# A change to a kernel

A Trainium2 kernel in Tile for eight cores. Each change is traced through the code before it is run; then its result is given, and at the end why.

## The inputs

From the reference program:

~~~python
kernel_name = 'mk_decoder_preln_d1_seqx_r8_5bb291'
~~~

The reference program's inputs, by name, type and shape, before any split over the cores:

~~~text
x: bfloat16 [8, 256, 128]
ctx_1024: bfloat16 [8, 256, 128]
L0_attn_norm_w: bfloat16 [128]
L0_attn_Wq: bfloat16 [128, 1024]
L0_attn_Wkv: bfloat16 [128, 2048]
L0_attn_Wout: bfloat16 [1024, 128]
L0_attn_Wg: bfloat16 [128, 16]
L0_ffn_Wg: bfloat16 [128, 12]
L0_ffn_Wup: bfloat16 [12, 128, 512]
L0_ffn_bup: bfloat16 [12, 512]
L0_ffn_Wdown: bfloat16 [12, 512, 128]
L0_ffn_bdown: bfloat16 [12, 128]
~~~

## The kernel

This version passes the check below.

~~~python
import numpy as np
import ml_dtypes
from concourse import bass, mybir
F32 = mybir.dt.float32
BF16 = mybir.dt.bfloat16
ALU = mybir.AluOpType
ACT = mybir.ActivationFunctionType
AX = mybir.AxisListType
EPS_LN = 1e-5
EPS_RMS = float(np.finfo(np.float32).eps)
NEG = -1e30
def input_shard_spec():
    b = ("core_a", "core_b", "hbm")
    return {"x": (b, None, None), "ctx_1024": (b, None, None)}
def _swap(a):
    return a.reshape(a.shape[:-1] + (a.shape[-1] // 2, 2))[..., ::-1].reshape(a.shape)
def _tables():
    d, half = 8, 4
    base = (np.arange(0, d, 2) + 0.4 * d) / (1.4 * d)
    pos = np.arange(256)
    sc = base[None, :] ** (pos / 512.0)[:, None]
    inv = 1.0 / 10000.0 ** (np.arange(half) / half)
    th = pos[:, None] * inv[None, :]
    gam = 1.0 - np.exp(np.linspace(np.log(1 / 32.0), np.log(1 / 512.0), 16))
    gp = gam[None, :] ** pos[:, None]
    sign = np.tile([-1.0, 1.0], 4)
    def tab(s, g):
        c = np.repeat(np.cos(th) * s, 2, -1)[:, None, :] * g[:, :, None]
        n = (np.repeat(np.sin(th) * s, 2, -1) * sign)[:, None, :] * g[:, :, None]
        return c.reshape(256, 128), n.reshape(256, 128)
    kc, ks = tab(1.0 / sc, 1.0 / gp)
    qc, qs = tab(sc, gp)
    out = [t.reshape(2, 128, 128).transpose(1, 0, 2) for t in (kc, ks, qc, _swap(qs))]
    return np.stack(out, 1)
def _consts():
    i = np.arange(128)
    lo = i % 64
    hi = 64 + i % 64
    ident = np.eye(128)
    mask_r = np.where(i[None, :] <= i[:, None], 0.0, NEG)
    mask_c = mask_r.T
    tri = (i[:, None] <= i[None, :]).astype(np.float64)
    ones = np.ones((128, 128))
    sel = np.zeros((128, 4, 128))
    for h in range(4):
        sel[h, h, :] = -1.0
        sel[64 + h, h, :] = -1.0
    cols = [
        ident,
        ident[lo],
        ident[hi],
        mask_r[lo],
        mask_r[hi][:, 64:128],
        mask_c[lo][:, 0:64],
        mask_c[hi],
        tri,
        ones,
        sel.reshape(128, 512),
    ]
    return np.concatenate(cols, 1).astype(ml_dtypes.bfloat16), _tables().astype(ml_dtypes.bfloat16)
def kernel(tc, ins, outs):
    nc = tc.nc
    x_d, ctx_d = ins["x"], ins["ctx_1024"]
    out_d = outs[0]
    pack_np, tab_np = _consts()
    pack_d = nc.inline_tensor(pack_np, name="cpack")
    tab_d = nc.inline_tensor(tab_np.reshape(128, 1024), name="ctab")
    id_d = nc.inline_tensor(np.eye(128, dtype=np.float32), name="cident")
    s4_np = np.repeat(np.eye(4), 128, axis=1).astype(ml_dtypes.bfloat16)
    s4_d = nc.inline_tensor(s4_np, name="csel4")
    import contextlib
    with contextlib.ExitStack() as st:
        cp = st.enter_context(tc.tile_pool(name="cp", bufs=1))
        wk = st.enter_context(tc.tile_pool(name="wk", bufs=2))
        hp = st.enter_context(tc.tile_pool(name="hp", bufs=3))
        psA = st.enter_context(tc.tile_pool(name="psA", bufs=3, space=bass.MemoryType.PSUM))
        psO = st.enter_context(tc.tile_pool(name="psO", bufs=2, space=bass.MemoryType.PSUM))
        E = mybir.EngineType
        st.enter_context(tc.manual_schedule(engines={E.PE, E.Activation, E.DVE, E.Pool, E.SP}))
        def tl(shape, dt, name, pool=cp):
            return pool.tile(list(shape), dt, name=name)
        x_bf = tl([128, 2, 128], BF16, "x_bf")
        nc.sync.dma_start(out=x_bf[:], in_=x_d[0].rearrange("(t p) d -> p t d", p=128))
        wq = tl([128, 1024], BF16, "wq")
        wkv = tl([128, 2048], BF16, "wkv")
        nc.sync.dma_start(out=wq[:, 0:512], in_=ins["L0_attn_Wq"][:, 0:512])
        id32 = tl([128, 128], F32, "id32")
        nc.scalar.dma_start(out=id32[:], in_=id_d[:, :])
        nw = tl([128, 1], BF16, "nw")
        nc.scalar.dma_start(out=nw[:], in_=ins["L0_attn_norm_w"][:].unsqueeze(1))
        nc.scalar.preload_act_table_set("natural_log_exp_and_others")
        nc.sync.dma_start(out=wkv[:, 0:512], in_=ins["L0_attn_Wkv"][:, 0:512])
        pack = tl([128, 1536], BF16, "pack")
        nc.sync.dma_start(out=pack[:], in_=pack_d[:, :])
        ctx = tl([128, 2, 128], BF16, "ctx")
        nc.sync.dma_start(out=ctx[:], in_=ctx_d[0].rearrange("(t p) d -> p t d", p=128))
        tab = tl([128, 4, 2, 128], BF16, "tab")
        nc.sync.dma_start(out=tab[:, 0:2], in_=tab_d[:, 0:512].rearrange("p (a t d) -> p a t d", a=2, t=2))
        awg = tl([128, 16], BF16, "awg")
        nc.sync.dma_start(out=wkv[:, 1024:2048], in_=ins["L0_attn_Wkv"][:, 1024:2048])
        nc.sync.dma_start(out=awg[:], in_=ins["L0_attn_Wg"][:, :])
        nc.sync.dma_start(out=wq[:, 512:1024], in_=ins["L0_attn_Wq"][:, 512:1024])
        nc.sync.dma_start(out=wkv[:, 512:1024], in_=ins["L0_attn_Wkv"][:, 512:1024])
        nc.sync.dma_start(out=tab[:, 2:4], in_=tab_d[:, 512:1024].rearrange("p (a t d) -> p a t d", a=2, t=2))
        wo = tl([128, 8, 128], BF16, "wo")
        nc.sync.dma_start(out=wo[:], in_=ins["L0_attn_Wout"].rearrange("(c p) d -> p c d", p=128))
        fwg = tl([128, 12], BF16, "fwg")
        nc.sync.dma_start(out=fwg[:], in_=ins["L0_ffn_Wg"][:, :])
        zwarm = tl([128, 512], BF16, "zwarm")
        nc.vector.memset(zwarm[:], 0.0)
        bupr = tl([128, 128], BF16, "bupr")
        nc.gpsimd.memset(bupr[:], 0.0)
        bup4 = tl([128, 12, 128], BF16, "bup4")
        nc.gpsimd.memset(bup4[:], 0.0)
        sel4 = tl([128, 512], BF16, "sel4")
        nc.gpsimd.memset(sel4[:], 0.0)
        nc.sync.dma_start(out=bupr[0:48, :], in_=ins["L0_ffn_bup"].rearrange("e (c h) -> (e c) h", h=128))
        nc.sync.dma_start(out=bup4[0:4], in_=ins["L0_ffn_bup"].rearrange("e (c h) -> c e h", h=128))
        nc.sync.dma_start(out=sel4[0:4, :], in_=s4_d[:, :])
        bdn = tl([12, 128], BF16, "bdn")
        nc.sync.dma_start(out=bdn[:], in_=ins["L0_ffn_bdown"][:, :])
        wup = tl([128, 12, 512], BF16, "wup")
        wdn = tl([128, 12, 4, 128], BF16, "wdn")
        for g in range(3):
            es = slice(4 * g, 4 * g + 4)
            nc.sync.dma_start(out=wup[:, es, :], in_=ins["L0_ffn_Wup"][es].rearrange("e d h -> d e h"))
            nc.sync.dma_start(out=wdn[:, es, :, :], in_=ins["L0_ffn_Wdown"][es].rearrange("e (c p) d -> p e c d", p=128))
        ident = pack[:, 0:128]
        id_a, id_b = pack[:, 128:256], pack[:, 256:384]
        mr_a, mr_b = pack[:, 384:512], pack[:, 512:576]
        mc_a, mc_b = pack[:, 576:640], pack[:, 640:768]
        tri = pack[:, 768:896]
        ones = pack[:, 896:1024]
        sel = pack[:, 1024:1536].rearrange("p (h j) -> p h j", h=4)
        phalf = tl([128, 1], F32, "phalf")
        nc.gpsimd.memset(phalf[:], -0.5)
        va = tl([128, 2, 16, 65], BF16, "va")
        nc.gpsimd.memset(va[:, :, :, 64:65], 1.0)
        mxs = [tl([128, 2, 2, 64], BF16, f"mx{gg}") for gg in range(2)]
        for m in mxs:
            nc.gpsimd.memset(m[:], 0.0)
        def warm(n):
            wp = psA.tile([128, 2, 512], F32, name="warm", tag="A")
            for i in range(n):
                nc.tensor.matmul(wp[:, i % 2, :], zwarm[:, 0:128], zwarm[:], start=True, stop=True)
        warm(11)
        st6 = tl([128, 2, 6], F32, "st6")
        mv1 = tl([128, 2, 2], F32, "mv1")
        for t in range(2):
            nc.vector.bn_stats(out=st6[:, t, :], in_=x_bf[:, t, :])
        for t in range(2):
            nc.vector.bn_aggr(out=mv1[:, t, :], in_=st6[:, t, :])
        ve1 = tl([128, 2], F32, "ve1")
        nc.vector.tensor_scalar(ve1[:], mv1[:, :, 1], 1.0 + EPS_RMS, EPS_RMS * EPS_LN, ALU.mult, ALU.add)
        rs1 = tl([128, 2], F32, "rs1")
        nc.scalar.activation(rs1[:], ve1[:], ACT.Ln)
        nc.scalar.activation(rs1[:], rs1[:], ACT.Exp, scale=-0.5)
        xm = tl([128, 2, 128], F32, "xm")
        for t in range(2):
            nc.vector.tensor_scalar(xm[:, t, :], x_bf[:, t, :], mv1[:, t, 0:1], None, ALU.subtract)
        z1 = tl([128, 2, 128], F32, "z1")
        for t in range(2):
            nc.vector.tensor_scalar(z1[:, t, :], xm[:, t, :], rs1[:, t : t + 1], None, ALU.mult)
        zt_ps = psO.tile([128, 2, 128], F32, name="zt_ps", tag="O")
        for t in range(2):
            nc.tensor.transpose(zt_ps[:, t, :], z1[:, t, :], id32[:])
        zt = tl([128, 256], BF16, "zt")
        nc.vector.tensor_scalar(zt[:], zt_ps[:].rearrange("p t n -> p (t n)"), nw[:], None, ALU.mult)
        qt = tl([128, 8, 256], BF16, "qt")
        kt = tl([128, 8, 256], BF16, "kt")
        def proj(w, c4, dst, eng):
            p = psA.tile([128, 4, 256], F32, name="qk_ps", tag="A")
            for c in range(4):
                cc = c4 * 4 + c
                nc.tensor.matmul(p[:, c, :], w[:, cc * 128 : cc * 128 + 128], zt[:], start=True, stop=True)
            for b in range(2):
                o = dst[:, c4 * 4 + 2 * b : c4 * 4 + 2 * b + 2, :]
                if eng == "act":
                    nc.scalar.copy(o, p[:, 2 * b : 2 * b + 2, :])
                else:
                    nc.vector.tensor_copy(o, p[:, 2 * b : 2 * b + 2, :])
        def vproj(t, hf):
            p = psO.tile([128, 8, 64], F32, name="v_ps", tag="O")
            nc.tensor.matmul(
                p[:], zt[:, t * 128 : t * 128 + 128], wkv[:, 1024 + hf * 512 : 1536 + hf * 512], start=True, stop=True
            )
            nc.scalar.copy(va[:, t, hf * 8 : hf * 8 + 8, 0:64], p[:])
        ga = tl([128, 2, 16], F32, "ga")
        gc = tl([128, 2, 16], F32, "gc")
        def gate():
            g_ps = psO.tile([128, 2, 16], F32, name="g_ps", tag="O")
            for t in range(2):
                nc.tensor.matmul(g_ps[:, t, :], zt[:, t * 128 : t * 128 + 128], awg[:], start=True, stop=True)
            nc.vector.tensor_scalar(gc[:], g_ps[:], -80.0, None, ALU.max)
            nc.scalar.activation(ga[:], gc[:], ACT.Exp, scale=-1.0)
            nc.gpsimd.tensor_scalar(ga[:], ga[:], 1.0, None, ALU.add)
        kp = tl([128, 2, 128], BF16, "kp")
        kp2 = tl([128, 2, 128], BF16, "kp2")
        kv = tl([128, 2, 16, 8, 8], BF16, "kv")
        zz = tl([128, 2, 1024], BF16, "zz")
        wr = tl([128, 2, 16, 8, 8], BF16, "wr")
        wr2 = tl([128, 2, 16, 8, 8], BF16, "wr2")
        def ret_kv():
            nc.gpsimd.tensor_tensor(kp[:], ctx[:], tab[:, 0], ALU.mult)
            for t in range(2):
                nc.gpsimd.tensor_tensor(
                    kp2[:, t].rearrange("p (c two) -> p c two", two=2),
                    ctx[:, t].rearrange("p (c two) -> p c two", two=2)[:, :, ::-1],
                    tab[:, 1, t].rearrange("p (c two) -> p c two", two=2),
                    ALU.mult,
                )
            nc.gpsimd.tensor_tensor(kp[:], kp[:], kp2[:], ALU.add)
            for t in range(2):
                nc.gpsimd.tensor_tensor(
                    kv[:, t],
                    ctx[:, t].rearrange("p (h e) -> p h e", e=8).unsqueeze(3).to_broadcast([128, 16, 8, 8]),
                    kp[:, t].rearrange("p (h d) -> p h d", d=8).unsqueeze(2).to_broadcast([128, 16, 8, 8]),
                    ALU.mult,
                )
        def ret_z(t, hf):
            p = psO.tile([128, 512], F32, name="zz_ps", tag="O")
            sl = lambda tt: kv[:, tt].rearrange("p h e d -> p (h e d)")[:, hf * 512 : hf * 512 + 512]
            if t == 1:
                nc.tensor.matmul(p[:], ones, sl(0), start=True, stop=False)
            nc.tensor.matmul(p[:], tri, sl(t), start=(t == 0), stop=True)
            nc.scalar.copy(zz[:, t, hf * 512 : hf * 512 + 512], p[:])
        def ret_w(t):
            z4 = zz[:, t].rearrange("p (h e d) -> p h e d", h=16, e=8)
            qc = tab[:, 2, t].rearrange("p (h d) -> p h d", d=8).unsqueeze(2).to_broadcast([128, 16, 8, 8])
            nc.gpsimd.tensor_tensor(wr[:, t], z4, qc, ALU.mult)
            for par in range(2):
                z4s = zz[:, t].rearrange("p (h e dd two) -> p h e dd two", h=16, e=8, two=2)[:, :, :, :, 1 - par]
                qs = tab[:, 3, t].rearrange("p (h dd two) -> p h dd two", dd=4, two=2)[:, :, :, par]
                nc.gpsimd.tensor_tensor(
                    wr2[:, t].rearrange("p h e (dd two) -> p h e dd two", two=2)[:, :, :, :, par],
                    z4s,
                    qs.unsqueeze(2).to_broadcast([128, 16, 8, 4]),
                    ALU.mult,
                )
            nc.gpsimd.tensor_tensor(wr[:, t], wr[:, t], wr2[:, t], ALU.add)
        woa = tl([128, 8, 129], BF16, "woa")
        def wo_aug():
            wm = tl([128, 8], F32, "wm")
            nc.vector.tensor_reduce(wm[:], wo[:], AX.X, ALU.add)
            nc.vector.tensor_scalar(woa[:, :, 128], wm[:], 1.0 / 128, None, ALU.mult)
            nc.scalar.copy(woa[:, :, 0:128], wo[:])
        bup = tl([128, 48], F32, "bup")
        fwg32 = tl([128, 12], F32, "fwg32")
        def bup_t():
            bt_ps = psO.tile([128, 128], BF16, name="bt_ps", tag="O")
            nc.tensor.transpose(bt_ps[:], bupr[:], ident)
            nc.scalar.copy(bup[:], bt_ps[:, 0:48])
            nc.scalar.copy(fwg32[:], fwg[:])
        ot = tl([128, 8, 256], BF16, "ot")
        def rows(par):
            return slice(par * 64, par * 64 + 64)
        def q_of(h, t):
            return qt[rows(h % 2), h // 2, t * 128 : t * 128 + 128]
        def k_of(h, t):
            return kt[rows(h % 2), h // 2, t * 128 : t * 128 + 128]
        def mask_rows(dst, par):
            r = rows(par)
            nc.tensor.matmul(dst, id_a[r], mr_a[r], start=True, stop=False)
            nc.tensor.matmul(dst[:, 64:128], id_b[r], mr_b[r], start=False, stop=False)
        def mask_cols(dst, par):
            r = rows(par)
            nc.tensor.matmul(dst[:, 0:64], id_a[r], mc_a[r], start=False, stop=False)
            nc.tensor.matmul(dst, id_b[r], mc_b[r], start=False, stop=False)
        def s0_unit(gg):
            s0 = psA.tile([128, 2, 4, 128], F32, name="s0", tag="A")
            for i in range(4):
                for par in range(2):
                    mask_rows(s0[:, par, i, :], par)
                for par in range(2):
                    h = 8 * gg + 2 * i + par
                    nc.tensor.matmul(s0[:, par, i, :], q_of(h, 0), k_of(h, 0), start=False, stop=True)
            nc.vector.tensor_reduce(mxs[gg][:, 0, :, 0:4], s0[:], AX.X, ALU.max)
        def s1_unit(gg, a):
            s1 = psA.tile([128, 2, 2, 256], F32, name="s1", tag="A")
            for i2 in range(2):
                for par in range(2):
                    mask_rows(s1[:, par, i2, 128:256], par)
                for par in range(2):
                    h = 8 * gg + 4 * a + 2 * i2 + par
                    nc.tensor.matmul(s1[:, par, i2, 128:256], q_of(h, 1), k_of(h, 1), start=False, stop=True)
                for par in range(2):
                    h = 8 * gg + 4 * a + 2 * i2 + par
                    nc.tensor.matmul(s1[:, par, i2, 0:128], q_of(h, 1), k_of(h, 0), start=True, stop=True)
            nc.vector.tensor_reduce(mxs[gg][:, 1, :, 2 * a : 2 * a + 2], s1[:], AX.X, ALU.max)
        mts = {}
        def mt_unit(gg):
            mt_ps = psO.tile([128, 2, 128], F32, name="mt_ps", tag="O")
            for t in range(2):
                nc.tensor.matmul(mt_ps[:, t, :], mxs[gg][:, t].rearrange("p a c -> p (a c)"), ident, start=True, stop=True)
            mts[gg] = tl([128, 256], BF16, "mt", wk)
            nc.vector.tensor_copy(mts[gg][:], mt_ps[:].rearrange("p t n -> p (t n)"))
        p0s, p1s = {}, {}
        def t0_unit(gg, a):
            mt = mts[gg]
            t0 = psA.tile([128, 2, 2, 256], F32, name="t0", tag="A")
            for i2 in range(2):
                for par in range(2):
                    nc.tensor.matmul(t0[:, par, i2, :], sel[rows(par), 2 * a + i2, :], mt[rows(par), :], start=True, stop=False)
                for par in range(2):
                    mask_cols(t0[:, par, i2, 0:128], par)
                for par in range(2):
                    h = 8 * gg + 4 * a + 2 * i2 + par
                    nc.tensor.matmul(t0[:, par, i2, :], k_of(h, 0), qt[rows(par), h // 2, :], start=False, stop=True)
            p0 = tl([128, 2, 2, 256], BF16, f"p0{gg}{a}")
            nc.scalar.activation(p0[:], t0[:], ACT.Exp, scale=0.125)
            p0s[gg, a] = p0
        def t1_unit(gg):
            mt = mts[gg]
            t1 = psA.tile([128, 2, 4, 128], F32, name="t1", tag="A")
            for i in range(4):
                for par in range(2):
                    nc.tensor.matmul(t1[:, par, i, :], sel[rows(par), i, :], mt[rows(par), 128:256], start=True, stop=False)
                for par in range(2):
                    mask_cols(t1[:, par, i, :], par)
                for par in range(2):
                    h = 8 * gg + 2 * i + par
                    nc.tensor.matmul(t1[:, par, i, :], k_of(h, 1), q_of(h, 1), start=False, stop=True)
            p1 = tl([128, 2, 4, 128], BF16, f"p1{gg}")
            nc.scalar.activation(p1[:], t1[:], ACT.Exp, scale=0.125)
            p1s[gg] = p1
        ons = {}
        def pv_unit(gg, t):
            o = psA.tile([128, 2, 512], F32, name="o_ps", tag="A")
            o5 = o[:, :, 0:260].rearrange("p b (i d) -> p b i d", d=65)
            for b in range(2):
                for i in range(4):
                    h = 8 * gg + 4 * b + i
                    par, i2 = i % 2, i // 2
                    p0 = p0s[gg, b]
                    if t == 0:
                        nc.tensor.matmul(o5[:, b, i, :], p0[:, par, i2, 0:128], va[:, 0, h, :], start=True, stop=True)
                    else:
                        nc.tensor.matmul(o5[:, b, i, :], p0[:, par, i2, 128:256], va[:, 0, h, :], start=True, stop=False)
                        nc.tensor.matmul(o5[:, b, i, :], p1s[gg][:, par, 2 * b + i2, :], va[:, 1, h, :], start=False, stop=True)
            gr = tl([128, 2, 4], F32, "gr", wk)
            nc.vector.tensor_tensor(
                gr[:], o5[:, :, :, 64], ga[:, t, 8 * gg : 8 * gg + 8].rearrange("p (b i) -> p b i", b=2), ALU.mult
            )
            nc.vector.reciprocal(gr[:], gr[:])
            on = tl([128, 2, 4, 64], BF16, "on", wk)
            nc.vector.tensor_tensor(on[:], o5[:, :, :, 0:64], gr[:].unsqueeze(3).to_broadcast([128, 2, 4, 64]), ALU.mult)
            ons[gg, t] = on
        def ot_unit(gg, t):
            on = ons[gg, t]
            ot_ps = psO.tile([128, 4, 128], BF16, name="ot_ps", tag="O")
            for c in range(4):
                nc.tensor.transpose(
                    ot_ps[:, c, :], on[:].rearrange("p b i d -> p (b i d)")[:, c * 128 : c * 128 + 128], ident
                )
            nc.scalar.copy(ot[:, 4 * gg : 4 * gg + 4, t * 128 : t * 128 + 128], ot_ps[:])
        proj(wq[:], 0, qt, "act")
        proj(wkv[:, 0:1024], 0, kt, "dve")
        s1_unit(0, 0)
        s1_unit(0, 1)
        s0_unit(0)
        ret_kv()
        proj(wq[:], 1, qt, "act")
        proj(wkv[:, 0:1024], 1, kt, "act")
        vproj(0, 0)
        vproj(1, 0)
        mt_unit(0)
        t0_unit(0, 0)
        s1_unit(1, 0)
        t0_unit(0, 1)
        s1_unit(1, 1)
        t1_unit(0)
        s0_unit(1)
        gate()
        ret_z(0, 0)
        ret_z(0, 1)
        vproj(0, 1)
        vproj(1, 1)
        mt_unit(1)
        ret_w(0)
        t0_unit(1, 0)
        pv_unit(0, 0)
        t0_unit(1, 1)
        pv_unit(0, 1)
        t1_unit(1)
        nc.scalar.preload_act_table(ACT.Gelu)
        ret_z(1, 0)
        ret_z(1, 1)
        ret_w(1)
        ot_unit(0, 0)
        pv_unit(1, 0)
        wo_aug()
        ot_unit(0, 1)
        pv_unit(1, 1)
        mean2 = tl([128, 2], F32, "mean2")
        xc = tl([128, 2, 128], BF16, "xc")
        sq = tl([128, 2, 128], BF16, "sq")
        ss = tl([128, 2], F32, "ss")
        ve2 = tl([128, 2], F32, "ve2")
        rs2 = tl([128, 2], F32, "rs2")
        pr = tl([128, 2, 16, 8, 8], BF16, "pr")
        pr4 = tl([128, 2, 128, 4], BF16, "pr4")
        pr2 = tl([128, 2, 128, 2], BF16, "pr2")
        ro = tl([128, 2, 128], F32, "ro")
        x3 = tl([128, 2, 128], F32, "x3")
        st3 = tl([128, 2, 6], F32, "st3")
        mv3 = tl([128, 2, 2], F32, "mv3")
        ve3 = tl([128, 2], F32, "ve3")
        rs3 = tl([128, 2], F32, "rs3")
        z3 = tl([128, 2, 128], F32, "z3")
        z3t = tl([128, 2, 128], BF16, "z3t")
        z3f = tl([128, 2, 128], F32, "z3f")
        def yproj(t):
            y_ps = psO.tile([128, 129], F32, name="y_ps", tag="O")
            for c in range(8):
                nc.tensor.matmul(y_ps[:], ot[:, c, t * 128 : t * 128 + 128], woa[:, c, :], start=(c == 0), stop=(c == 7))
            ym = tl([128, 1], F32, "ym", wk)
            nc.vector.tensor_copy(ym[:], y_ps[:, 128:129])
            nc.vector.scalar_tensor_tensor(xc[:, t], y_ps[:, 0:128], ym[:], xm[:, t], ALU.subtract, ALU.add)
            nc.gpsimd.tensor_tensor(mean2[:, t : t + 1], ym[:], mv1[:, t, 0:1], ALU.add)
        def ln2(t):
            nc.scalar.activation(sq[:, t], xc[:, t], ACT.Square, accum_out=ss[:, t : t + 1])
            nc.gpsimd.tensor_scalar(ve2[:, t : t + 1], ss[:, t : t + 1], 1.0 / 128, EPS_LN, ALU.mult, ALU.add)
            nc.gpsimd.tensor_tensor(rs2[:, t : t + 1], ve2[:, t : t + 1], phalf[:], ALU.pow)
        def ret_out(t):
            nc.vector.tensor_tensor(
                pr[:, t],
                xc[:, t].rearrange("p (h d) -> p h d", d=8).unsqueeze(2).to_broadcast([128, 16, 8, 8]),
                wr[:, t],
                ALU.mult,
            )
            p8 = pr[:, t].rearrange("p h e d -> p (h e) d")
            nc.vector.tensor_tensor(pr4[:, t], p8[:, :, 0:4], p8[:, :, 4:8], ALU.add)
            nc.vector.tensor_tensor(pr2[:, t], pr4[:, t, :, 0:2], pr4[:, t, :, 2:4], ALU.add)
            nc.vector.tensor_tensor(ro[:, t], pr2[:, t, :, 0], pr2[:, t, :, 1], ALU.add)
            nc.vector.scalar_tensor_tensor(x3[:, t], ro[:, t], rs2[:, t : t + 1], xc[:, t], ALU.mult, ALU.add)
        def ln3(t):
            nc.vector.bn_stats(out=st3[:, t, :], in_=x3[:, t, :])
            nc.vector.bn_aggr(out=mv3[:, t, :], in_=st3[:, t, :])
            nc.gpsimd.tensor_scalar(ve3[:, t : t + 1], mv3[:, t, 1:2], 1.0, EPS_LN, ALU.mult, ALU.add)
            nc.gpsimd.tensor_tensor(rs3[:, t : t + 1], ve3[:, t : t + 1], phalf[:], ALU.pow)
        def z3_unit(t):
            nc.vector.tensor_scalar(z3[:, t, :], x3[:, t, :], mv3[:, t, 0:1], rs3[:, t : t + 1], ALU.subtract, ALU.mult)
            z3_ps = psO.tile([128, 128], F32, name="z3_ps", tag="O")
            nc.tensor.transpose(z3_ps[:], z3[:, t, :], id32[:])
            nc.scalar.copy(z3t[:, t], z3_ps[:])
            nc.vector.tensor_copy(z3f[:, t], z3_ps[:])
        cw = tl([128, 2, 12], F32, "cw")
        cwt = tl([12, 2, 128], BF16, "cwt")
        acc = tl([128, 2, 128], F32, "acc")
        def router_a(t):
            lg_ps = psO.tile([128, 12], F32, name="lg_ps", tag="O")
            nc.tensor.matmul(lg_ps[:], z3f[:, t], fwg32[:], start=True, stop=True)
            lg = tl([128, 12], F32, "lg", wk)
            nc.vector.tensor_copy(lg[:], lg_ps[:])
            v8 = tl([128, 8], F32, "v8", wk)
            nc.vector.max(v8[:], lg[:])
            th = tl([128, 12], F32, "th", wk)
            nc.vector.tensor_scalar(th[:], lg[:], v8[:, 0:1], None, ALU.subtract)
            nc.scalar.activation(th[:], th[:], ACT.Tanh, scale=0.5)
            nc.vector.memset(v8[:, 3:8], 3e38)
            lm = tl([128, 12], F32, "lm", wk)
            nc.vector.match_replace(out=lm[:], in_to_replace=v8[:], in_values=lg[:], imm_value=-3e38)
            return th, lm
        def router_b(t, th, lm):
            den = tl([128, 12], F32, "den", wk)
            nc.vector.tensor_scalar(den[:], th[:], -1.0, 1.0, ALU.mult, ALU.add)
            nc.vector.reciprocal(den[:], den[:])
            nc.vector.scalar_tensor_tensor(th[:], th[:], 1.0, den[:], ALU.add, ALU.mult)
            sm = tl([128, 1], F32, "sm", wk)
            nc.vector.scalar_tensor_tensor(lm[:], lm[:], -3e38, th[:], ALU.is_equal, ALU.mult, accum_out=sm[:])
            nc.vector.reciprocal(sm[:], sm[:])
            nc.vector.tensor_scalar(cw[:, t], lm[:], sm[:], None, ALU.mult)
            cwt_ps = psO.tile([12, 128], F32, name="cwt_ps", tag="O")
            nc.tensor.transpose(cwt_ps[:], cw[:, t], id32[:])
            nc.vector.tensor_copy(cwt[:, t], cwt_ps[:])
            bd_ps = psO.tile([128, 128], F32, name="bd_ps", tag="O")
            nc.tensor.matmul(bd_ps[:], cwt[:, t, :], bdn[:], start=True, stop=True)
            nc.vector.scalar_tensor_tensor(acc[:, t], bd_ps[:], mean2[:, t : t + 1], x3[:, t], ALU.add, ALU.add)
        mines = [tl([128, 128], BF16, f"mine{t}") for t in range(2)]
        everys = [tl([128, 8, 128], BF16, f"every{t}") for t in range(2)]
        hgs = {}
        def up(t, p, kind):
            u = psA.tile([128, 2, 4, 128], F32, name="u", tag="A")
            for b in range(2):
                e = 2 * p + b
                if kind == "pe":
                    nc.tensor.matmul(u[:, b].rearrange("p c n -> p (c n)"), bup4[:, e, :], sel4[:], start=True, stop=False)
                for c in range(4):
                    nc.tensor.matmul(
                        u[:, b, c, :], wup[:, e, c * 128 : c * 128 + 128], z3t[:, t], start=(kind != "pe"), stop=(kind != "pe" or c == 3)
                    )
            hg = hp.tile([128, 2, 4, 128], BF16, name="hg")
            src = u
            if kind != "pe":
                hb = hp.tile([128, 2, 4, 128], BF16, name="hb")
                bb = bup[:, 8 * p : 8 * p + 8].rearrange("p (b c) -> p b c", b=2).unsqueeze(3).to_broadcast([128, 2, 4, 128])
                nc.vector.tensor_tensor(hb[:], u[:], bb, ALU.add)
                src = hb
            nc.scalar.activation(hg[:], src[:], ACT.Gelu)
            hgs[t, p] = hg
        def down(t, p):
            hg = hgs[t, p]
            d = psO.tile([128, 2, 128], F32, name="dn", tag="O")
            for b in range(2):
                e = 2 * p + b
                for c in range(4):
                    nc.tensor.matmul(d[:, b, :], hg[:, b, c, :], wdn[:, e, c, :], start=(c == 0), stop=(c == 3))
            for b in range(2):
                e = 2 * p + b
                dst = mines[t][:] if e == 11 else acc[:, t]
                nc.vector.scalar_tensor_tensor(dst, d[:, b], cw[:, t, e : e + 1], acc[:, t], ALU.mult, ALU.add)
        def send(t):
            with tc.collective(replica_groups=[list(range(8))], shared_outs=[everys[t][:]], sems=1) as cc:
                (recv,) = cc.sems
                cc.remote_dma_broadcast_einops(everys[t][:], mines[t][:], remote_sem=recv, repeat="R p f -> S p R f")
                cc.wait_inc(recv, 16, acquire=[everys[t][:]])
            nc.sync.dma_start(
                out=out_d[:, t * 128 : t * 128 + 128, :].rearrange("r p d -> p r d"),
                in_=everys[t][:],
            )
        bup_t()
        ot_unit(1, 0)
        yproj(0)
        ln2(0)
        ret_out(0)
        ot_unit(1, 1)
        yproj(1)
        ln3(0)
        ln2(1)
        warm(6)
        z3_unit(0)
        ret_out(1)
        up(0, 0, "pe")
        th0, lm0 = router_a(0)
        ln3(1)
        up(0, 1, "pe")
        z3_unit(1)
        router_b(0, th0, lm0)
        down(0, 0)
        up(0, 2, "pe")
        th1, lm1 = router_a(1)
        down(0, 1)
        up(0, 3, "pe")
        router_b(1, th1, lm1)
        down(0, 2)
        seq = [(0, 4, "dve"), (0, 5, "pe"), (1, 0, "dve"), (1, 1, "pe"), (1, 2, "dve"), (1, 3, "pe"), (1, 4, "dve"), (1, 5, "pe")]
        prev = (0, 3)
        for t, p, kind in seq:
            up(t, p, kind)
            down(*prev)
            if prev == (0, 5):
                send(0)
            prev = (t, p)
        down(*prev)
        send(1)
~~~

## The check

Each version is built for the chip and then run in the instruction-level simulator with its race detector on. The run must end, and the outputs must be finite and agree with the reference within bounds. A version can fail by a data race, a semaphore race, a deadlock, NaN or inf, wrong values, a read of memory that it has not written, or a refusal by the build. The simulator fills memory that was never written with NaN and refuses most reads of bytes that still belong to an earlier tile. Tile gives a tile its slot at its first write; tiles of one tag take their slots in the order in which the code first writes them, while other ready work may be reordered; a deadlock over slots is found when the kernel is built.

## Change 1, to the kernel above

~~~diff
--- before.py
+++ after.py
@@ -72,7 +72,7 @@
     with contextlib.ExitStack() as st:
         cp = st.enter_context(tc.tile_pool(name="cp", bufs=1))
         wk = st.enter_context(tc.tile_pool(name="wk", bufs=2))
-        hp = st.enter_context(tc.tile_pool(name="hp", bufs=3))
+        hp = st.enter_context(tc.tile_pool(name="hp", bufs=6))
         psA = st.enter_context(tc.tile_pool(name="psA", bufs=3, space=bass.MemoryType.PSUM))
         psO = st.enter_context(tc.tile_pool(name="psO", bufs=2, space=bass.MemoryType.PSUM))
         E = mybir.EngineType
@@ -83,27 +83,28 @@
         nc.sync.dma_start(out=x_bf[:], in_=x_d[0].rearrange("(t p) d -> p t d", p=128))
         wq = tl([128, 1024], BF16, "wq")
         wkv = tl([128, 2048], BF16, "wkv")
-        nc.sync.dma_start(out=wq[:, 0:512], in_=ins["L0_attn_Wq"][:, 0:512])
         id32 = tl([128, 128], F32, "id32")
         nc.scalar.dma_start(out=id32[:], in_=id_d[:, :])
-        nw = tl([128, 1], BF16, "nw")
-        nc.scalar.dma_start(out=nw[:], in_=ins["L0_attn_norm_w"][:].unsqueeze(1))
         nc.scalar.preload_act_table_set("natural_log_exp_and_others")
-        nc.sync.dma_start(out=wkv[:, 0:512], in_=ins["L0_attn_Wkv"][:, 0:512])
-        pack = tl([128, 1536], BF16, "pack")
-        nc.sync.dma_start(out=pack[:], in_=pack_d[:, :])
         ctx = tl([128, 2, 128], BF16, "ctx")
         nc.sync.dma_start(out=ctx[:], in_=ctx_d[0].rearrange("(t p) d -> p t d", p=128))
         tab = tl([128, 4, 2, 128], BF16, "tab")
         nc.sync.dma_start(out=tab[:, 0:2], in_=tab_d[:, 0:512].rearrange("p (a t d) -> p a t d", a=2, t=2))
+        nc.sync.dma_start(out=wq[:, 0:512], in_=ins["L0_attn_Wq"][:, 0:512])
+        nw = tl([128, 1], BF16, "nw")
+        nc.scalar.dma_start(out=nw[:], in_=ins["L0_attn_norm_w"][:].unsqueeze(1))
+        nc.sync.dma_start(out=wkv[:, 0:512], in_=ins["L0_attn_Wkv"][:, 0:512])
+        pack = tl([128, 1536], BF16, "pack")
+        nc.sync.dma_start(out=pack[:, 0:768], in_=pack_d[:, 0:768])
         awg = tl([128, 16], BF16, "awg")
         nc.sync.dma_start(out=wkv[:, 1024:2048], in_=ins["L0_attn_Wkv"][:, 1024:2048])
-        nc.sync.dma_start(out=awg[:], in_=ins["L0_attn_Wg"][:, :])
+        nc.sync.dma_start(out=pack[:, 768:1536], in_=pack_d[:, 768:1536])
         nc.sync.dma_start(out=wq[:, 512:1024], in_=ins["L0_attn_Wq"][:, 512:1024])
         nc.sync.dma_start(out=wkv[:, 512:1024], in_=ins["L0_attn_Wkv"][:, 512:1024])
+        nc.sync.dma_start(out=awg[:], in_=ins["L0_attn_Wg"][:, :])
         nc.sync.dma_start(out=tab[:, 2:4], in_=tab_d[:, 512:1024].rearrange("p (a t d) -> p a t d", a=2, t=2))
-        wo = tl([128, 8, 128], BF16, "wo")
-        nc.sync.dma_start(out=wo[:], in_=ins["L0_attn_Wout"].rearrange("(c p) d -> p c d", p=128))
+        woa = tl([128, 8, 129], BF16, "woa")
+        nc.sync.dma_start(out=woa[:, :, 0:128], in_=ins["L0_attn_Wout"].rearrange("(c p) d -> p c d", p=128))
         fwg = tl([128, 12], BF16, "fwg")
         nc.sync.dma_start(out=fwg[:], in_=ins["L0_ffn_Wg"][:, :])
         zwarm = tl([128, 512], BF16, "zwarm")
@@ -143,7 +144,52 @@
             wp = psA.tile([128, 2, 512], F32, name="warm", tag="A")
             for i in range(n):
                 nc.tensor.matmul(wp[:, i % 2, :], zwarm[:, 0:128], zwarm[:], start=True, stop=True)
-        warm(11)
+        warm(9)
+        kp = tl([128, 2, 128], BF16, "kp")
+        kp2 = tl([128, 2, 128], BF16, "kp2")
+        kv = tl([128, 2, 16, 8, 8], BF16, "kv")
+        zz = tl([128, 2, 1024], BF16, "zz")
+        wr = tl([128, 2, 16, 8, 8], BF16, "wr")
+        wr2 = tl([128, 2, 16, 8, 8], BF16, "wr2")
+        def ret_kp():
+            nc.vector.tensor_tensor(kp[:], ctx[:], tab[:, 0], ALU.mult)
+            for t in range(2):
+                nc.vector.tensor_tensor(
+                    kp2[:, t].rearrange("p (c two) -> p c two", two=2),
+                    ctx[:, t].rearrange("p (c two) -> p c two", two=2)[:, :, ::-1],
+                    tab[:, 1, t].rearrange("p (c two) -> p c two", two=2),
+                    ALU.mult,
+                )
+            nc.vector.tensor_tensor(kp[:], kp[:], kp2[:], ALU.add)
+        def ret_kv():
+            for t in range(2):
+                nc.gpsimd.tensor_tensor(
+                    kv[:, t],
+                    ctx[:, t].rearrange("p (h e) -> p h e", e=8).unsqueeze(3).to_broadcast([128, 16, 8, 8]),
+                    kp[:, t].rearrange("p (h d) -> p h d", d=8).unsqueeze(2).to_broadcast([128, 16, 8, 8]),
+                    ALU.mult,
+                )
+        def ret_z(t, hf):
+            p = psO.tile([128, 512], F32, name="zz_ps", tag="O")
+            sl = lambda tt: kv[:, tt].rearrange("p h e d -> p (h e d)")[:, hf * 512 : hf * 512 + 512]
+            if t == 1:
+                nc.tensor.matmul(p[:], ones, sl(0), start=True, stop=False)
+            nc.tensor.matmul(p[:], tri, sl(t), start=(t == 0), stop=True)
+            nc.scalar.copy(zz[:, t, hf * 512 : hf * 512 + 512], p[:])
+        def ret_w(t):
+            z4 = zz[:, t].rearrange("p (h e d) -> p h e d", h=16, e=8)
+            qc = tab[:, 2, t].rearrange("p (h d) -> p h d", d=8).unsqueeze(2).to_broadcast([128, 16, 8, 8])
+            nc.gpsimd.tensor_tensor(wr[:, t], z4, qc, ALU.mult)
+            for par in range(2):
+                z4s = zz[:, t].rearrange("p (h e dd two) -> p h e dd two", h=16, e=8, two=2)[:, :, :, :, 1 - par]
+                qs = tab[:, 3, t].rearrange("p (h dd two) -> p h dd two", dd=4, two=2)[:, :, :, par]
+                nc.gpsimd.tensor_tensor(
+                    wr2[:, t].rearrange("p h e (dd two) -> p h e dd two", two=2)[:, :, :, :, par],
+                    z4s,
+                    qs.unsqueeze(2).to_broadcast([128, 16, 8, 4]),
+                    ALU.mult,
+                )
+            nc.gpsimd.tensor_tensor(wr[:, t], wr[:, t], wr2[:, t], ALU.add)
         st6 = tl([128, 2, 6], F32, "st6")
         mv1 = tl([128, 2, 2], F32, "mv1")
         for t in range(2):
@@ -161,6 +207,7 @@
         z1 = tl([128, 2, 128], F32, "z1")
         for t in range(2):
             nc.vector.tensor_scalar(z1[:, t, :], xm[:, t, :], rs1[:, t : t + 1], None, ALU.mult)
+        ret_kp()
         zt_ps = psO.tile([128, 2, 128], F32, name="zt_ps", tag="O")
         for t in range(2):
             nc.tensor.transpose(zt_ps[:, t, :], z1[:, t, :], id32[:])
@@ -194,56 +241,10 @@
             nc.vector.tensor_scalar(gc[:], g_ps[:], -80.0, None, ALU.max)
             nc.scalar.activation(ga[:], gc[:], ACT.Exp, scale=-1.0)
             nc.gpsimd.tensor_scalar(ga[:], ga[:], 1.0, None, ALU.add)
-        kp = tl([128, 2, 128], BF16, "kp")
-        kp2 = tl([128, 2, 128], BF16, "kp2")
-        kv = tl([128, 2, 16, 8, 8], BF16, "kv")
-        zz = tl([128, 2, 1024], BF16, "zz")
-        wr = tl([128, 2, 16, 8, 8], BF16, "wr")
-        wr2 = tl([128, 2, 16, 8, 8], BF16, "wr2")
-        def ret_kv():
-            nc.gpsimd.tensor_tensor(kp[:], ctx[:], tab[:, 0], ALU.mult)
-            for t in range(2):
-                nc.gpsimd.tensor_tensor(
-                    kp2[:, t].rearrange("p (c two) -> p c two", two=2),
-                    ctx[:, t].rearrange("p (c two) -> p c two", two=2)[:, :, ::-1],
-                    tab[:, 1, t].rearrange("p (c two) -> p c two", two=2),
-                    ALU.mult,
-                )
-            nc.gpsimd.tensor_tensor(kp[:], kp[:], kp2[:], ALU.add)
-            for t in range(2):
-                nc.gpsimd.tensor_tensor(
-                    kv[:, t],
-                    ctx[:, t].rearrange("p (h e) -> p h e", e=8).unsqueeze(3).to_broadcast([128, 16, 8, 8]),
-                    kp[:, t].rearrange("p (h d) -> p h d", d=8).unsqueeze(2).to_broadcast([128, 16, 8, 8]),
-                    ALU.mult,
-                )
-        def ret_z(t, hf):
-            p = psO.tile([128, 512], F32, name="zz_ps", tag="O")
-            sl = lambda tt: kv[:, tt].rearrange("p h e d -> p (h e d)")[:, hf * 512 : hf * 512 + 512]
-            if t == 1:
-                nc.tensor.matmul(p[:], ones, sl(0), start=True, stop=False)
-            nc.tensor.matmul(p[:], tri, sl(t), start=(t == 0), stop=True)
-            nc.scalar.copy(zz[:, t, hf * 512 : hf * 512 + 512], p[:])
-        def ret_w(t):
-            z4 = zz[:, t].rearrange("p (h e d) -> p h e d", h=16, e=8)
-            qc = tab[:, 2, t].rearrange("p (h d) -> p h d", d=8).unsqueeze(2).to_broadcast([128, 16, 8, 8])
-            nc.gpsimd.tensor_tensor(wr[:, t], z4, qc, ALU.mult)
-            for par in range(2):
-                z4s = zz[:, t].rearrange("p (h e dd two) -> p h e dd two", h=16, e=8, two=2)[:, :, :, :, 1 - par]
-                qs = tab[:, 3, t].rearrange("p (h dd two) -> p h dd two", dd=4, two=2)[:, :, :, par]
-                nc.gpsimd.tensor_tensor(
-                    wr2[:, t].rearrange("p h e (dd two) -> p h e dd two", two=2)[:, :, :, :, par],
-                    z4s,
-                    qs.unsqueeze(2).to_broadcast([128, 16, 8, 4]),
-                    ALU.mult,
-                )
-            nc.gpsimd.tensor_tensor(wr[:, t], wr[:, t], wr2[:, t], ALU.add)
-        woa = tl([128, 8, 129], BF16, "woa")
         def wo_aug():
             wm = tl([128, 8], F32, "wm")
-            nc.vector.tensor_reduce(wm[:], wo[:], AX.X, ALU.add)
+            nc.vector.tensor_reduce(wm[:], woa[:, :, 0:128], AX.X, ALU.add)
             nc.vector.tensor_scalar(woa[:, :, 128], wm[:], 1.0 / 128, None, ALU.mult)
-            nc.scalar.copy(woa[:, :, 0:128], wo[:])
         bup = tl([128, 48], F32, "bup")
         fwg32 = tl([128, 12], F32, "fwg32")
         def bup_t():
@@ -356,41 +357,41 @@
         proj(wq[:], 0, qt, "act")
         proj(wkv[:, 0:1024], 0, kt, "dve")
         s1_unit(0, 0)
+        vproj(0, 0)
         s1_unit(0, 1)
+        vproj(1, 0)
+        ret_kv()
         s0_unit(0)
-        ret_kv()
+        ret_z(0, 0)
+        ret_z(0, 1)
+        ret_w(0)
         proj(wq[:], 1, qt, "act")
         proj(wkv[:, 0:1024], 1, kt, "act")
-        vproj(0, 0)
-        vproj(1, 0)
         mt_unit(0)
+        gate()
         t0_unit(0, 0)
         s1_unit(1, 0)
+        ret_z(1, 0)
         t0_unit(0, 1)
         s1_unit(1, 1)
+        ret_z(1, 1)
         t1_unit(0)
         s0_unit(1)
-        gate()
-        ret_z(0, 0)
-        ret_z(0, 1)
+        ret_w(1)
         vproj(0, 1)
         vproj(1, 1)
         mt_unit(1)
-        ret_w(0)
+        wo_aug()
         t0_unit(1, 0)
         pv_unit(0, 0)
         t0_unit(1, 1)
         pv_unit(0, 1)
         t1_unit(1)
-        nc.scalar.preload_act_table(ACT.Gelu)
-        ret_z(1, 0)
-        ret_z(1, 1)
-        ret_w(1)
         ot_unit(0, 0)
         pv_unit(1, 0)
-        wo_aug()
         ot_unit(0, 1)
         pv_unit(1, 1)
+        nc.scalar.preload_act_table(ACT.Gelu)
         mean2 = tl([128, 2], F32, "mean2")
         xc = tl([128, 2, 128], BF16, "xc")
         sq = tl([128, 2, 128], BF16, "sq")
@@ -409,6 +410,7 @@
         z3 = tl([128, 2, 128], F32, "z3")
         z3t = tl([128, 2, 128], BF16, "z3t")
         z3f = tl([128, 2, 128], F32, "z3f")
+        yms = {}
         def yproj(t):
             y_ps = psO.tile([128, 129], F32, name="y_ps", tag="O")
             for c in range(8):
@@ -416,11 +418,10 @@
             ym = tl([128, 1], F32, "ym", wk)
             nc.vector.tensor_copy(ym[:], y_ps[:, 128:129])
             nc.vector.scalar_tensor_tensor(xc[:, t], y_ps[:, 0:128], ym[:], xm[:, t], ALU.subtract, ALU.add)
-            nc.gpsimd.tensor_tensor(mean2[:, t : t + 1], ym[:], mv1[:, t, 0:1], ALU.add)
+            yms[t] = ym
         def ln2(t):
-            nc.scalar.activation(sq[:, t], xc[:, t], ACT.Square, accum_out=ss[:, t : t + 1])
-            nc.gpsimd.tensor_scalar(ve2[:, t : t + 1], ss[:, t : t + 1], 1.0 / 128, EPS_LN, ALU.mult, ALU.add)
-            nc.gpsimd.tensor_tensor(rs2[:, t : t + 1], ve2[:, t : t + 1], phalf[:], ALU.pow)
+            nc.scalar.activation(sq[:, t], xc[:, t], ACT.Square, scale=128.0**-0.5, accum_out=ss[:, t : t + 1])
+            nc.gpsimd.scalar_tensor_tensor(rs2[:, t : t + 1], ss[:, t : t + 1], EPS_LN, phalf[:], ALU.add, ALU.pow)
         def ret_out(t):
             nc.vector.tensor_tensor(
                 pr[:, t],
@@ -436,14 +437,16 @@
         def ln3(t):
             nc.vector.bn_stats(out=st3[:, t, :], in_=x3[:, t, :])
             nc.vector.bn_aggr(out=mv3[:, t, :], in_=st3[:, t, :])
-            nc.gpsimd.tensor_scalar(ve3[:, t : t + 1], mv3[:, t, 1:2], 1.0, EPS_LN, ALU.mult, ALU.add)
-            nc.gpsimd.tensor_tensor(rs3[:, t : t + 1], ve3[:, t : t + 1], phalf[:], ALU.pow)
+            nc.gpsimd.scalar_tensor_tensor(rs3[:, t : t + 1], mv3[:, t, 1:2], EPS_LN, phalf[:], ALU.add, ALU.pow)
+        z3ps = {}
         def z3_unit(t):
             nc.vector.tensor_scalar(z3[:, t, :], x3[:, t, :], mv3[:, t, 0:1], rs3[:, t : t + 1], ALU.subtract, ALU.mult)
             z3_ps = psO.tile([128, 128], F32, name="z3_ps", tag="O")
             nc.tensor.transpose(z3_ps[:], z3[:, t, :], id32[:])
             nc.scalar.copy(z3t[:, t], z3_ps[:])
-            nc.vector.tensor_copy(z3f[:, t], z3_ps[:])
+            z3ps[t] = z3_ps
+        def z3f_unit(t):
+            nc.vector.tensor_copy(z3f[:, t], z3ps[t][:])
         cw = tl([128, 2, 12], F32, "cw")
         cwt = tl([12, 2, 128], BF16, "cwt")
         acc = tl([128, 2, 128], F32, "acc")
@@ -475,6 +478,7 @@
             nc.vector.tensor_copy(cwt[:, t], cwt_ps[:])
             bd_ps = psO.tile([128, 128], F32, name="bd_ps", tag="O")
             nc.tensor.matmul(bd_ps[:], cwt[:, t, :], bdn[:], start=True, stop=True)
+            nc.gpsimd.tensor_tensor(mean2[:, t : t + 1], yms[t][:], mv1[:, t, 0:1], ALU.add)
             nc.vector.scalar_tensor_tensor(acc[:, t], bd_ps[:], mean2[:, t : t + 1], x3[:, t], ALU.add, ALU.add)
         mines = [tl([128, 128], BF16, f"mine{t}") for t in range(2)]
         everys = [tl([128, 8, 128], BF16, f"every{t}") for t in range(2)]
@@ -518,38 +522,44 @@
                 out=out_d[:, t * 128 : t * 128 + 128, :].rearrange("r p d -> p r d"),
                 in_=everys[t][:],
             )
-        bup_t()
         ot_unit(1, 0)
         yproj(0)
         ln2(0)
         ret_out(0)
         ot_unit(1, 1)
         yproj(1)
+        ln2(1)
         ln3(0)
-        ln2(1)
+        bup_t()
         warm(6)
         z3_unit(0)
         ret_out(1)
+        z3f_unit(0)
         up(0, 0, "pe")
         th0, lm0 = router_a(0)
         ln3(1)
         up(0, 1, "pe")
+        router_b(0, th0, lm0)
+        up(0, 2, "pe")
         z3_unit(1)
-        router_b(0, th0, lm0)
+        z3f_unit(1)
+        up(0, 3, "pe")
         down(0, 0)
-        up(0, 2, "pe")
         th1, lm1 = router_a(1)
+        up(0, 4, "pe")
         down(0, 1)
-        up(0, 3, "pe")
         router_b(1, th1, lm1)
+        up(0, 5, "pe")
         down(0, 2)
-        seq = [(0, 4, "dve"), (0, 5, "pe"), (1, 0, "dve"), (1, 1, "pe"), (1, 2, "dve"), (1, 3, "pe"), (1, 4, "dve"), (1, 5, "pe")]
-        prev = (0, 3)
+        seq = [(1, 0, "dve"), (1, 1, "pe"), (1, 2, "dve"), (1, 3, "dve"), (1, 4, "dve"), (1, 5, "pe")]
+        pend = [(0, 3), (0, 4), (0, 5)]
         for t, p, kind in seq:
             up(t, p, kind)
-            down(*prev)
-            if prev == (0, 5):
+            pend.append((t, p))
+            d = pend.pop(0)
+            down(*d)
+            if d == (0, 5):
                 send(0)
-            prev = (t, p)
-        down(*prev)
+        for d in pend:
+            down(*d)
         send(1)
~~~

### Trace

1. The diff, hunk by hunk.
- `hp` goes from 3 to 6 buffers (tags `hg`, `hb`, 2 KiB per partition each).
- Input DMAs are reordered. `pack` arrives in two pieces, 0:768 and 768:1536. `wo` disappears, and its DMA writes `woa[:, :, 0:128]`.
- `warm(11)` becomes `warm(9)`. The `ret_*` helpers move up, and `ret_kp` is split out of `ret_kv` onto VectorE.
- `ret_kp()` is called after `z1`.
- The old helper block goes. `wo_aug` reduces from `woa` and loses its ScalarE copy.
- Attention units are reordered (psA tag A, psO tag O). The Gelu preload moves later.
- `yproj` saves `ym` in `yms`. `ln2` and `ln3` use `gpsimd.scalar_tensor_tensor`.
- `z3_unit` is split, and `z3f_unit` reads the saved PSUM tile. The `mean2` add moves into `router_b`.
- The tail is reordered: `bup_t` later, a `pend` list of downs, new `kind` values.

2. Space. `hg` and `hb` grow from 12 to 24 KiB together, and `wo` gives back 2 KiB. Among the large tiles are `wup` 12, `wdn` 12, `p0*` 8, `p1*` 4, `qt`+`kt` 8, `kv`+`zz`+`wr`+`wr2`+`pr` 20, `wq`+`wkv` 6, `va` about 4, `everys` 4, `pack`+`bup4` 6 KiB. With `hp` and the small tiles the sum is well under 150 KiB, against roughly 208 KiB usable by the Trainium skill's SBUF page. PSUM is unchanged: 3 tiles of two banks plus 2 of one bank make 8.

3. Does every slice of `pack` have a writer? First piece: `ident`, `id_a`, `id_b`, `mr_a`, `mr_b`, `mc_a` (576:640), `mc_b` (640:768). Second piece: `tri`, `ones`, and `sel` up to 1536. No slice straddles 768, and both pieces are issued before any reader. `tab[:, 0:2]`, `ctx`, `nw` and `awg` are also all written before use.

4. Is `woa` complete before `yproj`? The DMA fills columns 0:128 of each of 8 rows; `nc.vector.tensor_scalar(woa[:, :, 128], ...)` fills column 128 from `wm`. 128 source rows per chunk match `"(c p) d -> p c d"`, and the destination row step is 129 elements with a contiguous last dim, which is dense in each run and starts on 2-byte addresses. That satisfies element alignment. `wo_aug()` stands before `yproj(0)`. No other line names `wo`.

5. Is `ret_kp` legal on VectorE? All operands are bf16 in SBUF and start at partition 0, so the quadrant hang condition does not arise. `[:, :, ::-1]` is a step of -1 within the free dims. The same products and the same bf16 roundings result. `kp` is written on VectorE, and `ret_kv` on GpSimd reads it later; both are tile accesses, so a wait is generated. Position after `z1` only needs `ctx` and `tab[:, 0:2]`, whose DMAs depend on nothing.

6. Could the attention reorder close a cycle across in-order engines? psO first writes now run: `zt_ps`, `v(0,0)`, `v(1,0)`, `zz(0,0)`, `zz(0,1)`, `mt(0)`, `g`, `zz(1,0)`, `zz(1,1)`, `v`, `v`, `mt(1)`, `ot...`. Each is read by ScalarE or VectorE in the same unit that writes it, so a third tile waits only on an earlier unit.
- `ret_z(0,0)` on TensorE waits for `kv` from `ret_kv()`, already earlier on GpSimd. `ret_kv` waits on `kp` only.
- `ret_w(0)` on GpSimd waits on ScalarE copies of `zz` and on `tab[:, 2:4]`.
- `gate()` adds 1.0 to `ga` on GpSimd after `ret_w(0)`; `pv_unit(0, 0)` comes later.
Every wait points backwards in text order, so no cycle.

7. Are producers before readers in the new attention order? `ret_z(1, 0)` uses `kv[:, 0]` and `kv[:, 1]`, both from `ret_kv`. `pv_unit(0, t)` reads `va` heads 0 to 7, from `vproj(0,0)` and `vproj(1,0)`. `pv_unit(1, t)` needs heads 8 to 15, written before `mt_unit(1)`. `p1s[1]` is set by `t1_unit(1)` ahead of `pv_unit(1, 0)`. Tag `on` with 2 slots: (0,0), (0,1), then `ot_unit(0,0)` releases before `pv_unit(1,0)`; likewise `ot_unit(0,1)` before `pv_unit(1,1)`. Good.

8. Activation tables. The last Exp is in `t1_unit(1)`, before the Gelu preload in both versions. Moving the preload past more copies takes no Exp across it. Square, Tanh and Gelu follow it as before.

9. Arithmetic of `ln2`. Square with `scale=128.0**-0.5` gives xc*xc/128, and `accum_out` gives the mean square. Then (ss + 1e-5) ** phalf with phalf = -0.5, by the order (in0 op0 scalar) op1 in1 which `yproj` also shows. The old form was the same value. `ln3` likewise: (var + 1e-5) ** -0.5. `phalf` is memset early on GpSimd.

10. Is `gpsimd.scalar_tensor_tensor` accepted? Operands are [128,1] fp32 in SBUF, no PSUM, scalar immediate; `ALU.pow` already runs on this engine through `tensor_tensor`, and add through `tensor_scalar`. The Trainium skill does not say whether this fused form exists on GpSimd. Nothing printed refuses it, but this stays the open point. `ve2` and `ve3` are left as tiles that are neither written nor read.

11. `ym` lifetime. Tag `ym` has 2 slots and exactly two allocations, `yproj(0)` and `yproj(1)`. The later reads `yms[0]` and `yms[1]` in `router_b` therefore meet their own data. `mean2[:, t]` is written just before the `acc` line that reads it.

12. `z3_ps` held longer. After `z3_unit(0)` only `ret_out(1)` intervenes, with no psO tile, then `z3f_unit(0)` frees it. `ret_out(1)` needs `rs2` of t = 1, from `ln2(1)`, which precedes `ln3(0)` on GpSimd. `z3_unit(1)` is followed at once by `z3f_unit(1)`. ScalarE and VectorE both read the bank; these are accesses to one tile, which Tile serialises by bank. `z3f` precedes `router_a` for each t.

13. `bup_t` after `yproj(1)`: `fwg32` is first read in `router_a(0)`, and `bup` in `up(1, 0, "dve")`, both later. Its psO tile is drained by ScalarE in the same unit.

14. Tail by hand. Before `seq`: ups (0,0) to (0,5), downs (0,0), (0,1), (0,2). `down(0, 0)` follows `router_b(0)`, so `cw` and `acc` exist. Most live `hg`: before `down(0,0)` four, (0,0)-(0,3); after `up(0,5)` four, 2 to 5. In `seq`, trip 1 does up (1,0), down (0,3); trip 3 does up (1,2), down (0,5), `send(0)`; trip 6 does up (1,5), down (1,2). Four live at most, below 6. Remaining (1,3), (1,4), (1,5), then `send(1)`. All 12 pairs are taken once, and `mines[t]` is written at e = 11 before its send.

15. Changed kinds. `up(0,4,"pe")` reads `bup4[:, 8]` and `[:, 9]`, inside 12. `up(1,3,"dve")` reads `bup[:, 24:32]`, index 4e + c for e = 6, 7: correct. TensorE waits at `cwt_ps` on VectorE, which waits on Tanh, which sits behind `gelu(0,0)` only. No loop.

16. Weighing. No unwritten read, lost slot or backward wait was found; values are algebraically unchanged. The riskiest new access is the late read of `z3ps[t]`, closed by `z3f_unit(0)` standing before any further psO first write. The remaining doubt is a build refusal of the fused GpSimd instruction. A pass is forecast.

Verdict before the run: it passes the check (chance of passing: 85 in 100).

### Result

The version was refused by the build.

~~~text
ValueError: I-699: Engine Pool is invalid for TensorScalarPtr instruction. Must be DVE. A scalar_tensor_tensor runs only on the Vector engine (DVE), and the compiler refuses the program. Use nc.vector.scalar_tensor_tensor
~~~

## Trying a fix

Step 10 left exactly this open: I-699 refuses scalar_tensor_tensor on Pool. Both rs2 in ln2 and rs3 in ln3 use it. Each needs an add and a pow in forms Pool already accepts here, through ve2 and ve3, keeping the folded 1/128 scale and the Pool placement.

~~~diff
--- before.py
+++ after.py
@@ -422,5 +422,6 @@
         def ln2(t):
             nc.scalar.activation(sq[:, t], xc[:, t], ACT.Square, scale=128.0**-0.5, accum_out=ss[:, t : t + 1])
-            nc.gpsimd.scalar_tensor_tensor(rs2[:, t : t + 1], ss[:, t : t + 1], EPS_LN, phalf[:], ALU.add, ALU.pow)
+            nc.gpsimd.tensor_scalar(ve2[:, t : t + 1], ss[:, t : t + 1], EPS_LN, None, ALU.add)
+            nc.gpsimd.tensor_tensor(rs2[:, t : t + 1], ve2[:, t : t + 1], phalf[:], ALU.pow)
         def ret_out(t):
             nc.vector.tensor_tensor(
@@ -438,5 +439,6 @@
             nc.vector.bn_stats(out=st3[:, t, :], in_=x3[:, t, :])
             nc.vector.bn_aggr(out=mv3[:, t, :], in_=st3[:, t, :])
-            nc.gpsimd.scalar_tensor_tensor(rs3[:, t : t + 1], mv3[:, t, 1:2], EPS_LN, phalf[:], ALU.add, ALU.pow)
+            nc.gpsimd.tensor_scalar(ve3[:, t : t + 1], mv3[:, t, 1:2], EPS_LN, None, ALU.add)
+            nc.gpsimd.tensor_tensor(rs3[:, t : t + 1], ve3[:, t : t + 1], phalf[:], ALU.pow)
         z3ps = {}
         def z3_unit(t):
~~~

Both forms occur in the passing kernel: an add with one immediate on ga, and a tensor_tensor pow against phalf. The values stay (ss + EPS_LN) and (variance + EPS_LN) to the power -0.5. ve2 and ve3 now take slots of a few bytes, with distinct columns per t. The remaining risk is a second fault behind the build refusal, in the reordered slots or the tail; the trace found none there. Chance of passing: 88 in 100.

The patched version passed the check.

The run confirms that the build accepts both split pairs and that the outputs agree with the reference; the patched version was not run on a chip. The patch cures the fault. It gives up the fusion: `rs2` and `rs3` each take two Pool instructions again, while the folded 1/128 scale stays. The message's own alternative, `nc.vector.scalar_tensor_tensor`, was not tried. Neither hunk was tested alone.

## Why change 1 failed

The rule is the message's: a `scalar_tensor_tensor` runs only on the Vector engine. The engine of the call decides, not the operands, the dtypes or the order of execution. Before the change these lines were protected because `ln2` and `ln3` did the add and the pow on GpSimd through `tensor_scalar` and `tensor_tensor`. The build yields no program, so nothing reaches a chip.

The trace in hindsight. Step 10 reached the deciding point and left it open. It noted that add and pow already ran on Pool through other instructions, which says nothing of the fused form. An ALU op is not an instruction. Step 16 did rank this refusal as the remaining doubt, yet forecast a pass.

The printed code gave a warning: every `scalar_tensor_tensor` in the passing kernel is on `nc.vector` (`yproj`, `ret_out`, `router_b`, `down`), and the passing `ln2` and `ln3` use separate GpSimd instructions for the add and the pow. That is a hint, not the rule.

Step 9 is right on values, and the patched version, which computes the same values, agreed with the reference. One smaller slip: step 15 says that Tanh sits behind `gelu(0,0)` only, which holds for t = 0; in code order the Tanh of `router_a(1)` follows the Gelus of `up(0, 0)` to `up(0, 3)`. Those depend only on earlier work, so its conclusion of no loop stands. Another small slip: step 6 says that `ret_kv` waits on `kp` only, but it also reads `ctx`; the DMA that fills `ctx` stands earlier, so no cycle follows.

To carry over. When a change fuses two GpSimd instructions into one, check that the fused instruction itself exists on Pool; `scalar_tensor_tensor` runs only on the Vector engine, whatever ALU ops it carries.
